# A change to a kernel

A Trainium2 kernel in raw Bass. Each change is traced through the code before it is run; then its result is given, and at the end why.

## The inputs

From the reference program:

~~~python
kernel_name = 'mk_early_fusion_d1_tok_img2048_r4_60660c'
~~~

The reference program's inputs, by name, type and shape:

~~~text
x: float32 [8, 192, 64, 2]
txt: float32 [8, 128, 512]
L0_tok_log_dt: float32 [192]
L0_tok_B_ri: float32 [192, 64, 2]
L0_tok_inv_A_real: float32 [192, 64]
L0_tok_A_imag: float32 [192, 64]
L0_attn_Wq: float32 [512, 512]
L0_attn_Wk: float32 [128, 512]
L0_attn_Wv: float32 [128, 512]
L0_attn_Wo: float32 [512, 512]
L0_attn_bo: float32 [512]
L0_ffn_w_gate: float32 [2048, 512]
L0_ffn_w_up: float32 [2048, 512]
L0_ffn_w_down: float32 [512, 2048]
~~~

## The kernel

This version passes the check below. Parts that the changes do not touch are left out, as marked.

~~~python
import math
from contextlib import ExitStack
import concourse.bass as bass
from concourse import mybir
F32 = mybir.dt.float32
BF16 = mybir.dt.bfloat16
I32 = mybir.dt.int32
ACT = mybir.ActivationFunctionType
ALU = mybir.AluOpType
AX = mybir.AxisListType
NB = 8
NH = 192
NS = 64
L = 512
TXT = 128
SEQ = NH + TXT
ROUND = 1.5 * 2.0 ** 23
TURN = 6.2831850
LN_EPS = 1e-5
class Chain:
    def __init__(self, eng, sem):
        self.eng, self.sem, self.n, self.base = eng, sem, 0, 0
    def __call__(self, ins):
        self.n += 1
        ins.then_inc(self.sem, 1)
        self.eng.wait_ge(self.sem, self.base + self.n)
    def loop(self, start, i, per):
        self.base, self.n = start + i * per, 0
class Mem:
    def __init__(self, nc, phase=""):
        self.nc, self.phase, self.ctx = nc, phase, ExitStack()
    def sb(self, name, shape, dt=F32):
        return self.ctx.enter_context(self.nc.sbuf_tensor(self.phase + name, shape, dt))
    def ps(self, name, shape, dt=F32):
        return self.ctx.enter_context(self.nc.psum_tensor(self.phase + name, shape, dt))
    def sem(self, name):
        return self.ctx.enter_context(self.nc.semaphore(self.phase + name))
def identities(nc, P):
    m = Mem(nc)
    with m.ctx:
        s = m.sem("id_step")
        with nc.Block() as block:
            @block.gpsimd
            def _(pool):
# ... lines 45 to 49 left out
                nc.gpsimd.tensor_copy(P["identb"][:], P["ident"][:]).then_inc(s, 1)
# ... lines 51 to 54 left out
def weights_piece(I, n):
    r = n % 4
    if n < 8:
        return I["w_gate" if n < 4 else "w_up"][512 * r:512 * r + 512, :].rearrange("(i p) f -> p i f", p=128)
    return I["w_down"][128 * r:128 * r + 128, :].rearrange("p (i f) -> p i f", i=4)
def ssm_phase(nc, I, P):
# ... lines 61 to 66 left out
    with m.ctx:
# ... lines 68 to 73 left out
        H0 = P["H0"]
        stg = P["room"][:, 0:16 * L].rearrange("p (t l) -> p t l", l=L)
# ... lines 76 to 93 left out
        PK = [m.ps(f"pk{i}", [128, 512]) for i in range(2)]
# ... lines 95 to 123 left out
        S = lambda i: sm[:, i, :]
# ... lines 125 to 132 left out
        with nc.Block() as block:
            @block.sync
            def _(sp):
# ... lines 136 to 157 left out
            def _(pool):
# ... lines 159 to 185 left out
            def _(dve):
                link = Chain(dve, s_dve)
                tt = nc.vector.tensor_tensor
                ts = nc.vector.tensor_scalar
# ... lines 190 to 285 left out
            def _(act):
# ... lines 287 to 294 left out
                for n, (name, r) in enumerate(aw_rows):
                    act.wait_ge(s_at, n + 1)
                    dst, src = P[name][:, :, 128 * r:128 * r + 128], PK[n % 2][:].rearrange("p (c x) -> p c x", c=4)
                    if name in ("wqT", "wkT"):
                        dst, src = dst.rearrange("p c (e h) -> p c h e", e=16), src.rearrange("p c (h e) -> p c h e", e=16)
# ... lines 300 to 343 left out
            def _(pe):
                T = nc.tensor.transpose
                pe.wait_ge(ld, 16 * 6)
                for j in range(4):
                    src = pA if j < 2 else pBd
# ... lines 349 to 394 left out
        self.sem, self.n = m.sem(name), n
    def this(self, b, k=None):
# ... lines 397 to 399 left out
def give_credits(nc, counts):
    with nc.Block() as block:
        @block.vector
# ... lines 403 to 538 stand in the diff
    TOK = ((0, 96), (96, 96), (192, 128))
    CH = ((0, 128), (192, 128), (128, 64))
    TERMS = 6
    KR = D * TERMS
# ... lines 543 to 545 left out
    NT = GH * SEQ // 128
    m = Mem(nc, "attention_")
    with m.ctx:
        at = [0]
        def carve(*shape):
            n = math.prod(shape)
            part = P["room"][:, at[0]:at[0] + n]
            at[0] += n
            names = "abc"[:len(shape)]
# ... lines 555 to 563 stand in the diff
        qs = [m.sb(f"qs{p}", [KR + 2, GH, SEQ], BF16) for p in range(NP)]
        qsf = [q[:].rearrange("k h t -> k (h t)") for q in qs]
        ks = [m.sb(f"ks{i}", [KR + 2, KVH, SEQ], BF16) for i in range(2)]
# ... lines 567 to 569 left out
        us = [m.sb(f"us{i}", [128, GH * SEQ // 128]) for i in range(2)]
        aT = [m.sb(f"aT{i}", [128, 4, SEQ]) for i in range(2)]
        ho = m.sb("ho", [128, 3, L])
        ST = [m.ps(f"ST{i}", [128, 2, 512]) for i in range(2)]
        R = m.ps("R", [128, 2, 512])
# ... lines 575 to 580 stand in the diff
        c_xp, c_xT = C("x_transposed", 4), C("x_copied", 4)
        c_pj = C("projected", 5)
        c_q1, c_r1, c_q2, c_q3 = C("part1", 5), C("rest1", 5), C("part2", 5), C("part3", 5)
# ... lines 584 to 593 left out
        c_wo, c_h1, c_hs = C("out_projected", 3), C("h1_ready", 3), C("h1_stored", 32)
        give_credits(nc, [c_x, c_r, c_xp, c_xT, c_pj, c_q1, c_r1, c_q2, c_q3, c_vp, c_v, c_kl, c_m, c_mr, c_mt, c_nm, c_s, c_e, c_av,
                          c_oe, c_rc, c_an, c_wo, c_h1, c_hs] + c_qd + c_ql + c_sh + c_os + c_ol + c_ul + c_rs + c_rb)
# ... lines 597 to 604 stand in the diff
            for b in range(NB - 3, NB + 1):
                step(b, b % 2, lambda d: 0 <= b + d < NB)
        def wait_moved(eng, c, b, p, before=0):
            wait(eng, c[p % 2], c[p % 2].this(b, 16 * (p // 2 + 1 - before)))
        def group(b, par, p, d):
            k = (p + d) // NP
            return b + k, (par + k) % 2, (p + d) % NP, k
        with nc.Block() as block:
            @block.sync
            def _(sp):
                def load_x(b):
                    bb = bass.ds(b, 1)
                    wait(sp, c_xp, c_xp.last(b))
                    sp.dma_start(xb[0:96, 0:2, :], xhd[bb, 0:NH, :].rearrange("o (k p) l -> (o p) k l", p=96)).then_inc(c_x.sem, 16)
                    sp.dma_start(xb[:, 2, :], xhd[bb, NH:, :].rearrange("o p l -> (o p) l")).then_inc(c_x.sem, 16)
                def load_residual(b):
                    bb = bass.ds(b, 1)
                    wait(sp, c_hs, c_hs.last(b))
                    sp.dma_start(ho[0:96, 0:2, :], h0d[bb, :, :].rearrange("o (k p) l -> (o p) k l", p=96)).then_inc(c_r.sem, 16)
                    sp.dma_start(ho[:, 2, :], I["txt"][bb, :, :].rearrange("o p l -> (o p) l")).then_inc(c_r.sem, 16)
                def store_h1(b):
                    wait(sp, c_h1, c_h1.this(b))
                    sp.dma_start(h1d[bass.ds(b * SEQ, NH), :].rearrange("(k p) l -> p k l", p=96), ho[0:96, 0:2, :]).then_inc(c_hs.sem, 16)
                    sp.dma_start(h1d[bass.ds(b * SEQ + NH, TXT), :], ho[:, 2, :]).then_inc(c_hs.sem, 16)
                def store_parts(b, n):
                    wait(sp, c_q3, c_q3.this(b, n + 1))
                    if n == 0:
                        wait(sp, c_kl, c_kl.last(b))
                    else:
                        wait(sp, c_ql[n - 1], c_ql[n - 1].last(b))
                    sp.dma_start(D_["parts"][n].rearrange("s x t -> x s t"), qp[:, n, :, :]).then_inc(c_qd[n].sem, 16)
                def load_queries(b, p):
                    wait(sp, c_s, c_s.last(b, 10 * p + 10))
                    wait(sp, c_qd[p + 1], c_qd[p + 1].this(b))
                    src = D_["parts"][p + 1].rearrange("s (e h) t -> s e (h t)", e=D)
                    for r0, r1, part in QSTACK:
                        k = (r1 - r0) // D
                        sp.dma_start(qsf[p][r0:r1, :], src[part:part + 1].to_broadcast([k, D, GH * SEQ])).then_inc(c_ql[p].sem, 16)
                def load_keys(b, par):
                    wait(sp, c_qd[0], c_qd[0].this(b))
                    src = D_["parts"][0].rearrange("s (e g) t -> (s e) (g t)", e=D)
                    for r0, r1, x0 in KSTACK:
                        sp.dma_start(ks[par][r0:r1].rearrange("k g t -> k (g t)"), src[x0:x0 + r1 - r0, :]).then_inc(c_kl.sem, 16)
                def load_shifts(b, p):
                    wait(sp, c_nm, c_nm.this(b, 2 * p + 2))
                    for n, part in enumerate((n1, n2)):
                        if n:
                            wait(sp, c_an, c_an.last(b, p + 1))
                        sp.dma_start(qsf[p][KR + n:KR + n + 1, :].rearrange("o (t x) -> o t x", x=128), part[p % 2][:]).then_inc(c_sh[p].sem, 16)
# ... lines 654 to 658 left out
                def load_outputs(b, par, p, last):
                    if last:
                        wait(sp, c_an, c_an.this(b, p - 1))
                    wait_moved(sp, c_os, b, p)
                    src = D_["outs"][p].rearrange("g (j r) t -> g j r t", j=GRP)
# ... lines 664 to 671 stand in the diff
                        bo, paro, po, ko = group(b, par, p, -2)
                        if has(ko):
                            load_outputs(bo, paro, po, not has(k1))
                        if has(k1):
                            load_shifts(b1, p1)
                        if has(k3):
                            load_queries(b3, p3)
# ... lines 679 to 682 left out
                        if p == 1 and has(2):
                            load_x(b + 2)
                        if p and has(1):
                            store_parts(b + 1, p + 1)
                        if p == 0 and has(1):
                            store_parts(b + 1, 0)
                        if has(-1 if p == 0 else 0):
                            store_outputs(*((b - 1, 3) if p == 0 else (b, p - 1)))
                        if p == 0 and has(1):
# ... lines 692 to 697 stand in the diff
            def _(pe):
                mm = nc.tensor.matmul
                def rows(b, par, p, i):
                    if i == 0:
                        wait(pe, c_ql[p], c_ql[p].this(b))
                        if p == 0:
                            wait(pe, c_kl, c_kl.this(b))
                    wait(pe, c_mr, c_mr.this(b, 10 * p + i))
                    for k in range(2):
                        t = 2 * i + k
                        ins = mm(R[:, k, 0:SEQ], qsf[p][0:KR, 128 * t:128 * t + 128], ks[par][0:KR, 2 * p + t // 10, :], start=True, stop=True)
                    ins.then_inc(c_m.sem, 1)
                def transpose_maxima(b, p):
                    wait(pe, c_mr, c_mr.this(b, 10 * p + 10))
                    wait(pe, c_oe, c_oe.this(b, 2 * p - 4))
                    nc.tensor.transpose(MT, mx[p % 2][:], P["ident"][:]).then_inc(c_mt.sem, 1)
# ... lines 714 to 744 left out
                def transpose_x(b, c, has_before):
                    if c == 0:
                        wait(pe, c_x, c_x.this(b))
                        if has_before:
                            wait(pe, c_h1, c_h1.this(b - 3))
                    else:
                        wait(pe, c_xT, c_xT.this(b, c))
                    for s, (t0, tn) in enumerate(TOK):
                        ins = nc.tensor.transpose(PJ[:, t0:t0 + tn], xb[0:tn, s, 128 * c:128 * c + 128], P["ident"][0:tn, 0:tn])
                    ins.then_inc(c_xp.sem, 1)
                def project(b, n, c, has_before=False):
# ... lines 756 to 768 left out
                def values(b, i):
                    ch, p0 = ((0, 0), (1, 0), (2, 0), (2, 64))[i]
                    if i == 0:
                        wait(pe, c_r1, c_r1.this(b, 3))
                    c0, cn = CH[ch]
                    for c in range(4):
                        ins = mm(PJ[p0:p0 + cn, 128 * ch:128 * ch + 128], xT[:, c, c0:c0 + cn], P["wvT"][:, c, :], start=(c == 0), stop=(c == 3))
                    if i == 3:
                        ins.then_inc(c_vp.sem, 1)
# ... lines 778 to 789 left out
                def step(b, par, has):
                    for p in range(NP):
                        br, parr, pr_, kr = group(b, par, p, 2)
                        bm, parm, pm, km = group(b, par, p, 1)
                        bw, parw, pw, kw = group(b, par, p, -1)
                        W = lambda gp, ch: has(kw) and weighted(bw, parw, pw, gp, ch, has(km))
                        T = lambda c: has(1) and transpose_x(b + 1, c, has(-1))
# ... lines 797 to 799 left out
                        X = lambda: has(km) and transpose_maxima(bm, pm)
                        for unit in range(10):
# ... lines 802 to 843 left out
                            else:
# ... lines 845 to 852 left out
                                elif unit == 4:
                                    W(1, 0), W(1, 1)
                                elif unit == 5:
                                    W(1, 2), O(1, 0), O(1, 1)
                                elif unit == 6:
                                    O(1, 2), O(1, 3)
                                elif unit == 8:
# ... lines 860 to 872 stand in the diff
                def part1(b, n):
                    wait(act, c_qd[n], c_qd[n].last(b))
                    wait(act, c_pj, c_pj.this(b, n + 1))
                    nc.scalar.copy(qp[:, n, 0, :], PJ[:, 0:SEQ]).then_inc(c_q1.sem, 1)
                def part2(b, n):
                    wait(act, c_r1, c_r1.this(b, n + 1))
                    nc.scalar.copy(qp[:, n, 1, :], rr[:]).then_inc(c_q2.sem, 1)
                def values(b, par):
                    wait(act, c_vp, c_vp.this(b))
                    nc.scalar.copy(vt[par][:, :, :, 0:16], PJ[:, 0:384].rearrange("p (s g d) -> p s g d", s=3, g=KVH)).then_inc(c_v.sem, 1)
                def store_inverses(b, p):
                    wait_moved(act, c_rb, b, p, 2)
                    wait(act, c_rc, c_rc.this(b, p + 1))
                    act.dma_start(D_["inverses"][p].rearrange("j (a x) -> (j a) x", x=GH * SEQ // 128), us[p % 2][:]).then_inc(c_rs[p % 2].sem, 16)
                def load_inverses(b, p):
                    wait_moved(act, c_rs, b, p)
                    act.dma_start(sn[p % 2], D_["inverses"][p].unsqueeze(1).to_broadcast([GH, D, SEQ])).then_inc(c_rb[p % 2].sem, 16)
                def copy_outputs(b, p, gp):
# ... lines 891 to 893 left out
                    nc.scalar.copy(os_[p % 2][:, gp, :], OA[:, 0:SEQ]).then_inc(c_oe.sem, 1)
                def step(b, par, has):
                    for p in range(NP):
                        bw, parw, pw, kw = group(b, par, p, -1)
                        O = lambda gp: has(kw) and copy_outputs(bw, pw, gp)
                        T = lambda c: has(1) and copy_x(b + 1, c)
                        A1 = lambda n: has(1) and part1(b + 1, n)
                        A2 = lambda n: has(1) and part2(b + 1, n)
                        for unit in range(10):
                            n = 10 * p + unit
                            if has(0):
# ... lines 905 to 907 left out
                                nc.scalar.activation(pr[p % 2][:, unit // 2, 2 * (unit % 2):2 * (unit % 2) + 2, :],
                                                     ST[n % 2][:, :, 0:SEQ], ACT.Exp).then_inc(c_e.sem, 1)
# ... lines 910 to 928 left out
                            elif p < 3:
# ... lines 930 to 937 left out
                                elif unit == 9 and p == 1 and has(1):
                                    values(b + 1, 1 - par)
                            else:
                                if unit == 2:
                                    O(0)
                                elif unit == 3:
                                    A1(4)
                                elif unit == 4:
# ... lines 946 to 951 stand in the diff
                tt = nc.gpsimd.tensor_tensor
                def part3(b, n):
                    wait(pool, c_q2, c_q2.this(b, n + 1))
                    tt(qp[:, n, 2, :], rr[:], qp[:, n, 1, :], ALU.subtract).then_inc(c_q3.sem, 1)
                def normalise(b, par, p):
                    wait_moved(pool, c_ol, b, p)
                    wait_moved(pool, c_rb, b, p)
                    tt(aT[par][:, p, :], aT[par][:, p, :], sn[p % 2], ALU.mult).then_inc(c_an.sem, 1)
                def step(b, par, has):
                    for p in range(NP):
                        bo, paro, po, ko = group(b, par, p, -2)
                        if has(1):
                            part3(b + 1, p + 1 if p else 0)
                        if has(ko):
# ... lines 966 to 977 stand in the diff
                    tt(rr[:], PJ[:, 0:SEQ], qp[:, n, 0, :], ALU.subtract).then_inc(c_r1.sem, 1)
                def maximum(b, p, i):
                    if i == 0:
                        wait(dve, c_mt, c_mt.this(b, p - 1) if p >= 2 else c_mt.last(b, p + 3))
                    wait(dve, c_m, c_m.this(b, 10 * p + i + 1))
                    nc.vector.reduce_max(mx[p % 2][:, 2 * i:2 * i + 2], R[:, :, 0:SEQ], axis=AX.X).then_inc(c_mr.sem, 1)
                def shifts(b, p):
                    wait(dve, c_mt, c_mt.this(b, p + 1))
                    wait(dve, c_sh[(p - 2) % NP], c_sh[(p - 2) % NP].this(b) if p >= 2 else c_sh[p + 2].last(b))
                    a, c = n1[p % 2], n2[p % 2]
                    nc.vector.tensor_scalar(a[:], MT, -1.0, None, ALU.mult).then_inc(c_nm.sem, 1)
                    wait(dve, c_nm, c_nm.this(b, 2 * p + 1))
                    nc.vector.scalar_tensor_tensor(c[:], MT, -1.0, a[:], ALU.mult, ALU.subtract).then_inc(c_nm.sem, 1)
                def invert(b, p):
                    wait_moved(dve, c_ul, b, p)
                    nc.vector.reciprocal(us[p % 2][:], us[p % 2][:]).then_inc(c_rc.sem, 1)
                def add_residual(b, s):
# ... lines 995 to 998 left out
                    tt(ho[0:tn, s, :], PJ[0:tn, :], ho[0:tn, s, :], ALU.add).then_inc(c_h1.sem, 1)
                def step(b, par, has):
                    for p in range(NP):
                        br, parr, pr_, kr = group(b, par, p, 2)
                        bm, parm, pm, km = group(b, par, p, 1)
                        bo, paro, po, ko = group(b, par, p, -2)
                        for unit in range(10):
                            if has(kr):
                                maximum(br, pr_, unit)
                            if unit == 0 and has(km):
                                shifts(bm, pm)
                            if has(1) and (p, unit) in ((0, 6), (1, 5), (2, 5), (3, 4)):
                                rest1(b + 1, (0, 2, 3, 4)[p])
                            if unit == 5 and has(ko):
                                invert(bo, po)
                            if p == 0 and unit == 9 and has(1):
                                rest1(b + 1, 1)
                            if p == 3 and unit == 7 and has(-1):
# ... lines 1017 to 1022 stand in the diff
    m = Mem(nc, "ffn_")
    with m.ctx:
        two = lambda name, shape, dt=F32: [m.sb(f"{name}{i}", shape, dt) for i in range(2)]
        ha, hf, hc = two("ha", [128, L]), two("hf", [128, L]), two("hc", [128, L])
        xq, xqT = two("xq", [128, L], BF16), two("xqT", [128, 4, 128], BF16)
        stt = two("st", [128, 6])
# ... lines 1029 to 1033 left out
        mh = m.sb("mh", [128, 1])
        dT = m.sb("dT", [128, 16, 512], BF16)
        bo = m.sb("bo", [128, L])
        stg = P["room"][:, 0:4 * 2048].rearrange("p (r f) -> p r f", r=4)
        qb = [m.sb(f"qb{i}", [128, 2048], BF16) for i in range(2)]
        s_bo = m.sem("bias_loaded")
        s_ld = [m.sem(f"down_piece_loaded{r}") for r in range(4)]
        s_r = m.sem("down_rounded_plus")
        s_qm = m.sem("down_clipped_above")
        s_q = m.sem("down_quantised")
        s_t = m.sem("down_transposed")
        s_e = [m.sem("down_copied_dve"), m.sem("down_copied_act")]
# ... lines 1046 to 1073 left out
        with nc.Block() as block:
            @block.sync
            def _(sp):
                def step(t, half, par, has):
                    if has(2):
                        if has(0):
                            sp.wait_ge(c_xq.sem, c_xq.this(t))
                        sp.dma_start(ha[par][:], h1d[bass.ds((t + 2) * 128, 128), :]).then_inc(ca[par].sem, 16)
                        if not has(1):
                            sp.dma_start(bo[:], I["bo"].partition_broadcast(128)).then_inc(s_bo, 16)
                    if has(1) and not has(0):
                        for r in range(4):
                            sp.dma_start(stg[:, r, :].rearrange("p (i f) -> p i f", i=4), weights_piece(I, 8 + r)).then_inc(s_ld[r], 16)
# ... lines 1087 to 1098 left out
            def _(pool):
                nc.gpsimd.memset(mh[:], -0.5)
                pool.wait_ge(s_bo, 16)
                def step(t, half, par, has):
# ... lines 1103 to 1117 left out
            def _(pe):
                mm, T = nc.tensor.matmul, nc.tensor.transpose
# ... lines 1120 to 1132 left out
                def step(t, half, par, has):
# ... lines 1134 to 1182 left out
            def _(act):
# ... lines 1184 to 1189 left out
                        A(hid[par][:, h], hid[par][:, h], ACT.Identity, scale=sc[par][:, IH:IH + 1], bias=P["cst"][:, 0:1]).then_inc(c_ht1.sem, 1)
                    else:
                        act.wait_ge(c_ht1.sem, c_ht1.this(t, k // 2 + 1))
                        A(hq[par][:, h], hid[par][:, h], ACT.Identity, bias=P["cst"][:, 1:2]).then_inc(c_ht2.sem, 1)
# ... lines 1194 to 1196 left out
                def step(t, half, par, has):
# ... lines 1198 to 1224 left out
            def _(dve):
                ts, tt, stn = nc.vector.tensor_scalar, nc.vector.tensor_tensor, nc.vector.scalar_tensor_tensor
                def moments(t, par):
                    dve.wait_ge(c_ab.sem, c_ab.this(t))
                    nc.vector.bn_stats(stt[par][:], ha[par][:]).then_inc(c_ch.sem, 1)
                    dve.wait_ge(c_ch.sem, c_ch.this(t, 1))
                    nc.vector.memset(sc[par][:, VE:VE + 1], LN_EPS)
                    nc.vector.bn_aggr(sc[par][:, MEAN:VAR + 1], stt[par][:]).then_inc(c_ag.sem, 1)
                def normalise_steps(t, par):
                    s = lambda k: sc[par][:, k:k + 1]
                    def link(ins, k):
                        ins.then_inc(c_ch.sem, 1)
                        dve.wait_ge(c_ch.sem, c_ch.this(t, k))
# ... lines 1238 to 1251 left out
                def quantise_down(r):
# ... lines 1253 to 1257 left out
                    ts(qb[r % 2][:], qb[r % 2][:], -1.0, None, ALU.max).then_inc(s_q, 1)
                def copy_down(r):
                    dve.wait_ge(s_t, 2 * r + 1)
                    nc.vector.tensor_copy(dT[:, 0:8, 128 * r:128 * r + 128], PH[0][:]).then_inc(s_e[0], 1)
                def step(t, half, par, has):
                    s = lambda k: sc[par][:, k:k + 1]
                    row_steps, rounding = normalise_steps(t + 1, 1 - par) if has(1) else (None, None)
                    for n in range(4):
                        if has(1) and n == 3:
                            dve.wait_ge(c_xt.sem, c_xt.this(t + 1))
                            ts(xqT[1 - par][:], PX[:, 0:4, :], -128.0, None, ALU.max).then_inc(c_xe.sem, 1)
# ... lines 1269 to 1279 left out
                        if has(-2) and n == 1:
# ... lines 1281 to 1283 left out
                            stn(oo[par][:], PD[:], s(SHD), hf[par][:], ALU.mult, ALU.add).then_inc(c_o.sem, 1)
                    if has(0) and not has(-1):
                        copy_down(3)
                    if has(0):
                        dve.wait_ge(c_mu.sem, c_mu.this(t))
                        nc.vector.tensor_reduce(s(AM2), hid[par][:], axis=AX.X, op=ALU.max, apply_absolute_value=True).then_inc(c_hch.sem, 1)
                        dve.wait_ge(c_hch.sem, c_hch.this(t, 1))
                        ts(s(SH), s(AM2), 1.0 / 127.0, LN_EPS, ALU.mult, ALU.add).then_inc(c_hch.sem, 1)
                        dve.wait_ge(c_hch.sem, c_hch.this(t, 2))
                        nc.vector.reciprocal(s(IH), s(SH)).then_inc(c_ih.sem, 1)
# ... lines 1294 to 1297 left out
def program(nc, I, out):
    P = {}
    h0d = nc.dram_tensor("h0_scratch", (NB, NH, L), F32, kind="Internal").ap()
    xhd = nc.dram_tensor("xh_scratch", (NB, SEQ, L), F32, kind="Internal").ap()
    h1d = nc.dram_tensor("h1_scratch", (NB * SEQ, L), F32, kind="Internal").ap()
    D_ = {"parts": [nc.dram_tensor(f"parts_scratch{n}", (3, 128, SEQ), BF16, kind="Internal").ap() for n in range(5)],
          "outs": [nc.dram_tensor(f"outs_scratch{p}", (2, 128, SEQ), F32, kind="Internal").ap() for p in range(4)],
          "inverses": [nc.dram_tensor(f"inverses_scratch{p}", (8, SEQ), F32, kind="Internal").ap() for p in range(4)]}
    m = Mem(nc)
    with m.ctx:
        P["ident"] = m.sb("ident", [128, 128])
        P["identb"] = m.sb("identb", [128, 128], BF16)
        P["cst"] = m.sb("cst", [128, 3])
        P["ws"] = m.sb("ws", [128, 3])
        P["inv"] = m.sb("inv", [128, 3])
        P["acc"] = m.sb("acc", [128, 3, 4])
        P["st"] = m.sb("st", [128, 24, 6])
        P["room"] = m.sb("room", [128, (16 + NB) * L])
        P["H0"] = P["room"][0:96, 0:16 * L].rearrange("p (t l) -> p t l", l=L)
        P["TX"] = P["room"][:, 16 * L:].rearrange("p (t l) -> p t l", l=L)
        for name, n in (("wqT", 512), ("wkT", 128), ("wvT", 128), ("woT", 512)):
            P[name] = m.sb(name, [128, 4, n])
        identities(nc, P)
# ... lines 1321 to 1327 stand in the diff
         "L0_tok_A_imag": "A_imag", "L0_attn_Wq": "Wq", "L0_attn_Wk": "Wk", "L0_attn_Wv": "Wv", "L0_attn_Wo": "Wo",
         "L0_attn_bo": "bo", "L0_ffn_w_gate": "w_gate", "L0_ffn_w_up": "w_up", "L0_ffn_w_down": "w_down"}
def kernel(**inputs):
# ... lines 1331 to 1344 left out
~~~

## The check

Each version is built for the chip and then run in the instruction-level simulator with its race detector on. The run must end, and the outputs must be finite and agree with the reference within bounds. A version can fail by a data race, a semaphore race, a deadlock, NaN or inf, wrong values, a read of memory that it has not written, or a refusal by the build. The simulator fills memory that was never written with NaN and refuses most reads of bytes that still belong to an earlier tile. The race detector takes semaphore waits and drains, with what follows from them, as order. Queue order serves between TensorE's matmuls and transposes, except in the row-tile case below; on another engine it does not order a compute instruction's write after an earlier compute instruction's read, whatever the distance. It also counts as data races, when nothing orders them, two engines on one PSUM bank and 32-partition quadrant, reads included; two matmuls from different row tiles of one tiling mode into one bank and quadrant; and two Pool instructions in which different Q7 cores both read or both write the same 16 partitions, the cores being counted from each operand's start partition. A wait on an engine's compute instruction covers its earlier compute instructions. Most reads of SBUF or PSUM bytes last written under another tensor's name are refused, padding included.

## Change 1, to the kernel above

~~~diff
--- before.py
+++ after.py
@@ -403,136 +403,6 @@
         def _(dve):
             for c in counts:
                 dve.sem_inc(c.sem, c.n)
-def norm_weights_phase(nc, I, P, h0d, xhd):
-    SLOTS = 6
-    m = Mem(nc, "norm_weights_")
-    with m.ctx:
-        H0, TX = P["H0"], P["TX"]
-        XB = [m.sb(f"XB{i}", [128, 8, L]) for i in range(3)]
-        st = P["st"]
-        mv = m.sb("mv", [128, 24, 2])
-        rs = m.sb("rs", [128, 24])
-        nb = m.sb("nb", [128, 24])
-        mh = m.sb("mh", [128, 24])
-        stg = m.sb("stg", [128, SLOTS, 2048])
-        qb = [m.sb(f"qb{i}", [128, 2048], BF16) for i in range(2)]
-        ones = m.sb("ones", [128, 128])
-        tot = m.sb("tot", [128, 3])
-        PT = [m.ps(f"pt{i}", [128, 16, 128], BF16) for i in range(3)]
-        PM = m.ps("pm", [128, 512])
-        s_st = m.sem("variances_ready")
-        s_bn = m.sem("moments_chain")
-        s_rs = m.sem("rstd_ready")
-        s_p = m.sem("norm_pool")
-        s_x = m.sem("rows_normalised_act")
-        s_x2 = m.sem("rows_normalised_dve")
-        s_nb = m.sem("offsets_ready")
-        s_xo = [m.sem(f"norm_rows_stored{g}") for g in range(3)]
-        s_ho = m.sem("sum_rows_stored")
-        s_ld = [m.sem(f"piece_loaded{r}") for r in range(SLOTS)]
-        s_c = m.sem("chain")
-        s_tot = m.sem("totals_ready")
-        s_pm = m.sem("totals_on_all")
-        s_inv = m.sem("inverse_scales")
-        s_r = m.sem("rounded_plus")
-        s_q = m.sem("quantised")
-        s_t = m.sem("transposed")
-        s_e = m.sem("copied")
-        group = lambda g: (TX, 128) if g == 0 else (H0[:, 8 * g - 8:8 * g, :], 96)
-        rows = lambda dram, g: (dram[:, NH:, :] if g == 0 else dram[:, 96 * g - 96:96 * g, :]).rearrange("c p l -> p c l")
-        with nc.Block() as block:
-            @block.sync
-            def _(sp):
-                for n in range(8):
-                    if n >= SLOTS:
-                        sp.wait_ge(s_q, n - SLOTS + 1)
-                    sp.dma_start(stg[:, n % SLOTS, :].rearrange("p (i f) -> p i f", i=4), weights_piece(I, n)).then_inc(s_ld[n % SLOTS], 16)
-            @block.gpsimd
-            def _(pool):
-                nc.gpsimd.memset(mh[:], -0.5).then_inc(s_p, 1)
-                for k in range(2):
-                    nc.gpsimd.dma_start(h0d[:, 96 * k:96 * k + 96, :].rearrange("c p l -> p c l"), H0[:, 8 * k:8 * k + 8, :]).then_inc(s_ho, 16)
-                pool.wait_ge(s_st, 1)
-                nc.gpsimd.tensor_scalar(rs[:], mv[:, :, 1], LN_EPS, None, ALU.add).then_inc(s_p, 1)
-                pool.wait_ge(s_p, 2)
-                nc.gpsimd.tensor_tensor(rs[:], rs[:], mh[:], ALU.pow).then_inc(s_rs, 1)
-                for g in (2, 0, 1):
-                    if g == 2:
-                        pool.wait_ge(s_x2, 8)
-                    else:
-                        pool.wait_ge(s_x, 8 * g + 8)
-                    nc.gpsimd.dma_start(rows(xhd, g), XB[g][0:group(g)[1]]).then_inc(s_xo[g], 16)
-                for g in range(3):
-                    pool.wait_ge(s_xo[g], 16)
-                pool.wait_ge(s_ho, 32)
-            @block.vector
-            def _(dve):
-                link = Chain(dve, s_c)
-                nc.vector.memset(ones[:], 1.0)
-                nc.vector.reduce_sum(tot[:], P["acc"][:], axis=AX.X).then_inc(s_tot, 1)
-                nc.vector.memset(mv[:], 1.0)
-                dve.wait_ge(s_pm, 1)
-                link(nc.vector.tensor_scalar(P["ws"][:], PM[:, 0:3], 1.0 / (2048 * 512), LN_EPS, ALU.mult, ALU.add))
-                nc.vector.reciprocal(P["inv"][:], P["ws"][:]).then_inc(s_inv, 1)
-                with dve.Fori(0, 16) as t:
-                    nc.vector.bn_stats(st[0:96, bass.ds(t + 8, 1), :], H0[:, bass.ds(t, 1), :]).then_inc(s_bn, 1)
-                dve.wait_ge(s_bn, 16)
-                for t in range(24):
-                    pt = 128 if t < 8 else 96
-                    ins = nc.vector.bn_aggr(mv[0:pt, t, :], st[0:pt, t, :])
-                ins.then_inc(s_st, 1)
-                def quantise(w, r, u):
-                    n = w * 4 + r
-                    dve.wait_ge(s_r, n + 1)
-                    dve.wait_ge(s_t, n + 1)
-                    nc.vector.tensor_scalar(qb[u][:], stg[:, n % SLOTS, :], ROUND, 1.0, ALU.subtract, ALU.min).then_inc(s_q, 1)
-                def copy_out(w, r, u):
-                    dve.wait_ge(s_t, w * 4 + r + 3)
-                    nc.vector.tensor_scalar(P["gT" if w == 0 else "uT"][:, :, 512 * r:512 * r + 512],
-                                            PT[u][:].rearrange("p (c i) x -> p c (i x)", c=4), -1.0, None, ALU.max).then_inc(s_e, 1)
-                quantise(0, 0, 0)
-                dve.wait_ge(s_rs, 1)
-                nc.vector.scalar_tensor_tensor(nb[:], mv[:, :, 0], -1.0, rs[:], ALU.mult, ALU.mult).then_inc(s_nb, 1)
-                for t in range(8):
-                    nc.vector.tensor_scalar(XB[2][0:96, t, :], H0[:, 8 + t, :], mv[0:96, 16 + t, 0:1],
-                                            rs[0:96, 16 + t:17 + t], ALU.subtract, ALU.mult).then_inc(s_x2, 1)
-                for n in range(8):
-                    if n < 7:
-                        quantise((n + 1) // 4, (n + 1) % 4, (n + 1) % 2)
-                    copy_out(n // 4, n % 4, n % 2)
-            @block.scalar
-            def _(act):
-                def round_piece(w, r):
-                    n = w * 4 + r
-                    act.wait_ge(s_ld[n % SLOTS], 16 * (n // SLOTS + 1))
-                    nc.scalar.activation(stg[:, n % SLOTS, :], stg[:, n % SLOTS, :], ACT.Identity,
-                                         scale=P["inv"][:, w:w + 1], bias=P["cst"][:, 0:1]).then_inc(s_r, 1)
-                act.wait_ge(s_inv, 1)
-                for n in range(SLOTS):
-                    round_piece(n // 4, n % 4)
-                act.wait_ge(s_nb, 1)
-                for g in range(2):
-                    src, pt = group(g)
-                    for t in range(8):
-                        n = 8 * g + t
-                        nc.scalar.activation(XB[g][0:pt, t, :], src[:, t, :], ACT.Identity,
-                                             scale=rs[0:pt, n:n + 1], bias=nb[0:pt, n:n + 1]).then_inc(s_x, 1)
-                for n in range(SLOTS, 8):
-                    round_piece(n // 4, n % 4)
-            @block.tensor
-            def _(pe):
-                pe.wait_ge(s_tot, 1)
-                nc.tensor.matmul(PM[:, 0:3], ones[:], tot[:], start=True, stop=True).then_inc(s_pm, 1)
-                for _ in range(2):
-                    nc.tensor.transpose(PT[2][:, 0, :], P["identb"][:], P["identb"][:]).then_inc(s_t, 1)
-                for w in range(2):
-                    with pe.Fori(0, 2) as i:
-                        for u in range(2):
-                            pe.wait_ge(s_q, w * 4 + i * 2 + u + 1)
-                            for c in range(4):
-                                for t in range(4):
-                                    ins = nc.tensor.transpose(PT[u][:, 4 * c + t, :], qb[u][:, 512 * t + 128 * c:512 * t + 128 * c + 128], P["identb"][:])
-                            ins.then_inc(s_t, 1)
 def attention_phase(nc, I, P, h0d, xhd, D_, h1d):
     HEADS, KVH, D, GRP = 32, 8, 16, 4
     NP = KVH // 2
@@ -555,9 +425,9 @@
             return part.rearrange(f"p ({' '.join(names)}) -> p {' '.join(names)}", **dict(zip(names, shape)))
         pr = [carve(5, GRP, SEQ), m.sb("pr1", [128, 5, GRP, SEQ])]
         os_ = [carve(2, SEQ) for _ in range(2)]
-        xT = carve(4, SEQ)
+        xT = m.sb("xT", [128, 4, SEQ])
         sn = [carve(SEQ) for _ in range(2)]
-        vt = [carve(3, KVH, 32), m.sb("vt1", [128, 3, KVH, 32])]
+        vt = [m.sb(f"vt{i}", [128, 3, KVH, 32]) for i in range(2)]
         xb = m.sb("xb", [128, 3, L])
         qp = m.sb("qp", [128, NP + 1, 3, SEQ], BF16)
         rr = m.sb("rr", [128, SEQ])
@@ -575,6 +445,38 @@
         OA = m.ps("OA", [128, 512])
         PJ = m.ps("PJ", [128, 512])
         MT = OA[0:NT, 384:512]
+        SLOTS = 3
+        H0, TX, st = P["H0"], P["TX"], P["st"]
+        stg = pr[1][:].rearrange("p k j t -> p (k j t)")[:, 0:SLOTS * 2048].rearrange("p (n f) -> p n f", n=SLOTS)
+        qb = [t[:].rearrange("p c t -> p (c t)").bitcast(BF16)[:, 0:2048] for t in aT]
+        PT = [t[:].rearrange("p a b -> p (a b)").bitcast(BF16) for t in ST]
+        mv = m.sb("mv", [128, 24, 2])
+        rs = m.sb("rs", [128, 24])
+        nb = m.sb("nb", [128, 24])
+        mh = m.sb("mh", [128, 24])
+        ones = m.sb("ones", [128, 128])
+        tot = m.sb("tot", [128, 3])
+        rsg, nbg = [t[:].rearrange("p (g c) -> p g c", c=NB) for t in (rs, nb)]
+        mvg = mv[:].rearrange("p (g c) v -> p g c v", c=NB)
+        GROUPS = (lambda t: t[:, :, 0], lambda t: t[:, 0, 1:], lambda t: t[:, 1:, 1:])
+        s_bn = m.sem("moments_chain")
+        s_var = m.sem("variances_ready")
+        s_mh = m.sem("exponents_set")
+        s_ve = m.sem("variances_offset")
+        s_rs = m.sem("rstd_ready")
+        s_nb = m.sem("offsets_ready")
+        s_nr = m.sem("rows_normalised")
+        s_ho = m.sem("sum_rows_stored")
+        s_xo = m.sem("norm_rows_stored")
+        s_ld = [m.sem(f"piece_loaded{r}") for r in range(SLOTS)]
+        s_tot = m.sem("totals_ready")
+        s_pm = m.sem("totals_on_all")
+        s_ws = m.sem("scales_ready")
+        s_inv = m.sem("inverse_scales")
+        s_r = m.sem("rounded_plus")
+        s_q = m.sem("quantised")
+        s_t = m.sem("transposed")
+        s_e = m.sem("copied")
         C = lambda name, n: Count(m, name, n)
         each = lambda name, n, k=NP: [C(f"{name}{i}", n) for i in range(k)]
         c_x, c_r = C("x_loaded", 32), C("residual_loaded", 32)
@@ -597,8 +499,7 @@
         def wait(eng, c, value):
             eng.wait_ge(c.sem, value)
         def batches(eng, step):
-            for b in (-1, 0):
-                step(b, b % 2, lambda d: 0 <= b + d < NB)
+            step(0, 0, lambda d: 0 <= d < NB)
             with eng.Fori(0, (NB - 4) // 2) as i:
                 for u in range(2):
                     step(i * 2 + 1 + u, 1 - u, lambda d: True)
@@ -664,8 +565,6 @@
                     sp.dma_start(us[p % 2][:], src[:, :, D, :].rearrange("g j (a x) -> g j a x", x=GH * SEQ // 128)).then_inc(c_ul[p % 2].sem, 16)
                     sp.dma_start(aT[par][:, p, :], src[:, :, 0:D, :]).then_inc(c_ol[p % 2].sem, 16)
                 def step(b, par, has):
-                    if not has(0) and has(1):
-                        load_x(b + 1)
                     for p in range(NP):
                         b3, par3, p3, k3 = group(b, par, p, 3)
                         b1, par1, p1, k1 = group(b, par, p, 1)
@@ -692,6 +591,20 @@
                             store_parts(b + 1, 1)
                     if has(-1):
                         store_h1(b - 1)
+                for k in range(2):
+                    sp.dma_start(h0d[:, 96 * k:96 * k + 96, :].rearrange("c p l -> p c l"), H0[:, 8 * k:8 * k + 8, :]).then_inc(s_ho, 16)
+                store_parts(0, 0)
+                store_parts(0, 1)
+                load_keys(0, 0)
+                load_queries(0, 0)
+                store_parts(0, 2)
+                load_queries(0, 1)
+                store_parts(0, 3)
+                load_shifts(0, 0)
+                load_queries(0, 2)
+                sp.wait_ge(s_xo, 16 * NB)
+                load_x(1)
+                store_parts(0, 4)
                 batches(sp, step)
                 wait(sp, c_hs, c_hs.this(NB - 1))
             @block.tensor
@@ -860,13 +773,40 @@
                                     O(2, 0), O(2, 1)
                                 elif unit == 9:
                                     O(2, 2), O(2, 3)
+                def piece(n):
+                    pe.wait_ge(s_q, n + 1)
+                    if n >= 2:
+                        pe.wait_ge(s_e, n - 1)
+                    for c in range(4):
+                        for t in range(4):
+                            ins = nc.tensor.transpose(PT[n % 2][:, 512 * c + 128 * t:512 * c + 128 * t + 128],
+                                                      qb[n % 2][:, 512 * t + 128 * c:512 * t + 128 * c + 128], P["identb"][:])
+                    ins.then_inc(s_t, 1)
+                pe.wait_ge(s_tot, 1)
+                mm(OA[:, 0:3], ones[:], tot[:], start=True, stop=True).then_inc(s_pm, 1)
+                for c in range(4):
+                    transpose_x(0, c, False)
+                for n in range(3):
+                    for c in range(4):
+                        project(0, n, c)
+                piece(0)
+                for i in range(4):
+                    values(0, i)
+                piece(1)
+                piece(2)
+                for p in range(2):
+                    for unit in range(10):
+                        rows(0, 0, p, unit)
+                        if p == 1 and unit == 0:
+                            transpose_maxima(0, 0)
+                        if unit < 4:
+                            project(0, 3 + p, unit)
+                        elif unit in ((5, 7, 9) if p == 0 else (5, 7)):
+                            piece(3 * p + 3 + (unit - 5) // 2)
+                pe.wait_ge(s_e, 8)
                 batches(pe, step)
             @block.scalar
             def _(act):
-                for v in vt:
-                    nc.scalar.activation(v[:, :, :, 16:32], P["ident"][:, 0:1].unsqueeze(2).unsqueeze(3).to_broadcast([128, 3, KVH, 16]),
-                                         ACT.Copy, scale=0.0, bias=1.0)
-                nc.scalar.activation(P["acc"][:, 0, 0:1], P["cst"][:, 2:3], ACT.Exp)
                 def copy_x(b, c):
                     wait(act, c_xp, c_xp.this(b, c + 1))
                     nc.scalar.copy(xT[:, c, :], PJ[:, 0:SEQ]).then_inc(c_xT.sem, 1)
@@ -946,6 +886,76 @@
                                     A2(4)
                                 elif unit == 5:
                                     O(1)
+                def load_piece(n):
+                    if n >= SLOTS:
+                        act.wait_ge(s_q, n - SLOTS + 1)
+                    act.dma_start(stg[:, n % SLOTS, :].rearrange("p (i f) -> p i f", i=4), weights_piece(I, n)).then_inc(s_ld[n % SLOTS], 16)
+                def round_piece(n):
+                    act.wait_ge(s_ld[n % SLOTS], 16 * (n // SLOTS + 1))
+                    w = n // 4
+                    nc.scalar.activation(stg[:, n % SLOTS, :], stg[:, n % SLOTS, :], ACT.Identity,
+                                         scale=P["inv"][:, w:w + 1], bias=P["cst"][:, 0:1]).then_inc(s_r, 1)
+                def normalise_text(c):
+                    nc.scalar.activation(TX[:, c, :], TX[:, c, :], ACT.Identity, scale=rs[:, c:c + 1], bias=nb[:, c:c + 1]).then_inc(s_nr, 1)
+                def normalise_rows(c):
+                    for k in range(2):
+                        n = NB * (k + 1) + c
+                        nc.scalar.activation(H0[:, NB * k + c, :], H0[:, NB * k + c, :], ACT.Identity,
+                                             scale=rs[0:96, n:n + 1], bias=nb[0:96, n:n + 1]).then_inc(s_nr, 1)
+                    act.wait_ge(s_nr, NB - 1 + 2 * c)
+                    act.dma_start(xhd[c, 0:NH, :].rearrange("(k p) l -> p k l", p=96),
+                                  H0.rearrange("p (k c) l -> p k c l", c=NB)[:, :, c, :]).then_inc(s_xo, 16)
+                for n in range(SLOTS):
+                    load_piece(n)
+                for v in vt:
+                    nc.scalar.activation(v[:, :, :, 16:32], P["ident"][:, 0:1].unsqueeze(2).unsqueeze(3).to_broadcast([128, 3, KVH, 16]),
+                                         ACT.Copy, scale=0.0, bias=1.0)
+                act.wait_ge(s_tot, 1)
+                nc.scalar.activation(P["acc"][:, 0, 0:1], P["cst"][:, 2:3], ACT.Exp)
+                act.wait_ge(s_nb, 1)
+                for c in range(1, 3):
+                    normalise_text(c)
+                for c in range(4):
+                    copy_x(0, c)
+                    normalise_text(c + 3)
+                normalise_text(7)
+                act.wait_ge(s_nr, 7)
+                act.dma_start(xhd[1:, NH:, :].rearrange("c p l -> p c l"), TX[:, 1:, :]).then_inc(s_xo, 16)
+                act.wait_ge(s_inv, 1)
+                round_piece(0)
+                part1(0, 0)
+                part2(0, 0)
+                round_piece(1)
+                part1(0, 1)
+                part2(0, 1)
+                load_piece(3)
+                round_piece(2)
+                part1(0, 2)
+                part2(0, 2)
+                load_piece(4)
+                values(0, 0)
+                load_piece(5)
+                round_piece(3)
+                act.wait_ge(s_nb, 2)
+                act.wait_ge(s_ho, 32)
+                normalise_rows(1)
+                normalise_rows(2)
+                load_piece(6)
+                round_piece(4)
+                part1(0, 3)
+                part2(0, 3)
+                normalise_rows(3)
+                load_piece(7)
+                round_piece(5)
+                normalise_rows(4)
+                normalise_rows(5)
+                round_piece(6)
+                normalise_rows(6)
+                normalise_rows(7)
+                round_piece(7)
+                part1(0, 4)
+                part2(0, 4)
+                act.wait_ge(s_xo, 16 * NB)
                 batches(act, step)
             @block.gpsimd
             def _(pool):
@@ -966,12 +976,24 @@
                             normalise(bo, paro, po)
                         if p == 0 and has(1):
                             part3(b + 1, 1)
+                def rstd(g):
+                    pool.wait_ge(s_var, g + 1)
+                    v, r = GROUPS[g](mvg[:, :, :, 1]), GROUPS[g](rsg)
+                    nc.gpsimd.tensor_scalar(r, v, LN_EPS, None, ALU.add).then_inc(s_ve, 1)
+                    pool.wait_ge(s_ve, g + 1)
+                    tt(r, r, GROUPS[g](mh[:].rearrange("p (g c) -> p g c", c=NB)), ALU.pow).then_inc(s_rs, 1)
+                nc.gpsimd.memset(mh[:], -0.5).then_inc(s_mh, 1)
+                pool.wait_ge(s_mh, 1)
+                rstd(0)
+                rstd(1)
+                part3(0, 0)
+                rstd(2)
+                for n in range(1, 5):
+                    part3(0, n)
                 batches(pool, step)
             @block.vector
             def _(dve):
                 tt = nc.vector.tensor_tensor
-                for k in ks:
-                    nc.vector.memset(k[KR:KR + 2, :, :], 1.0)
                 def rest1(b, n):
                     wait(dve, c_q1, c_q1.this(b, n + 1))
                     wait(dve, c_q3, c_q3.this(b, n))
@@ -1017,6 +1039,80 @@
                                 add_residual(b - 1, 1)
                         if p >= 2 and has(-1):
                             add_residual(b - 1, 2 * p - 4)
+                def moments(t):
+                    nc.vector.bn_stats(st[0:96, t, :], H0[:, t - NB, :]).then_inc(s_bn, 1)
+                def aggregate(ts):
+                    for t in ts:
+                        pt = 128 if t < NB else 96
+                        ins = nc.vector.bn_aggr(mv[0:pt, t, :], st[0:pt, t, :])
+                    ins.then_inc(s_var, 1)
+                def offsets(g):
+                    dve.wait_ge(s_rs, g + 1)
+                    nc.vector.scalar_tensor_tensor(GROUPS[g](nbg), GROUPS[g](mvg[:, :, :, 0]), -1.0, GROUPS[g](rsg), ALU.mult, ALU.mult).then_inc(s_nb, 1)
+                def quantise(n):
+                    dve.wait_ge(s_r, n + 1)
+                    if n >= 2:
+                        dve.wait_ge(s_t, n - 1)
+                    nc.vector.tensor_scalar(qb[n % 2], stg[:, n % SLOTS, :], ROUND, 1.0, ALU.subtract, ALU.min).then_inc(s_q, 1)
+                def copy_out(n):
+                    dve.wait_ge(s_t, n + 1)
+                    r = n % 4
+                    nc.vector.tensor_scalar(P["gT" if n < 4 else "uT"][:, :, 512 * r:512 * r + 512],
+                                            PT[n % 2].rearrange("p (c x) -> p c x", c=4), -1.0, None, ALU.max).then_inc(s_e, 1)
+                nc.vector.memset(mv[:], 1.0).then_inc(s_bn, 1)
+                nc.vector.memset(ones[:], 1.0)
+                nc.vector.reduce_sum(tot[:], P["acc"][:], axis=AX.X).then_inc(s_tot, 1)
+                moments(NB)
+                moments(2 * NB)
+                dve.wait_ge(s_bn, 3)
+                aggregate((0, NB, 2 * NB))
+                aggregate(range(1, NB))
+                dve.wait_ge(s_pm, 1)
+                nc.vector.tensor_scalar(P["ws"][:], OA[:, 0:3], 1.0 / (2048 * 512), LN_EPS, ALU.mult, ALU.add).then_inc(s_ws, 1)
+                dve.wait_ge(s_ws, 1)
+                nc.vector.reciprocal(P["inv"][:], P["ws"][:]).then_inc(s_inv, 1)
+                dve.wait_ge(s_rs, 1)
+                for k in range(3):
+                    t = (NB, 2 * NB, 0)[k]
+                    pt = 96 if t else 128
+                    src = H0[:, t - NB, :] if t else TX[:, 0, :]
+                    ins = nc.vector.tensor_scalar(xb[0:pt, k, :], src, mv[0:pt, t, 0:1], rs[0:pt, t:t + 1], ALU.subtract, ALU.mult)
+                ins.then_inc(c_x.sem, 32)
+                offsets(1)
+                rest = [NB * (k + 1) + c for c in range(1, NB) for k in range(2)]
+                for t in rest[:9]:
+                    moments(t)
+                rest1(0, 0)
+                for t in rest[9:]:
+                    moments(t)
+                dve.wait_ge(s_bn, 17)
+                aggregate(rest)
+                rest1(0, 1)
+                quantise(0)
+                rest1(0, 2)
+                quantise(1)
+                copy_out(0)
+                offsets(2)
+                quantise(2)
+                copy_out(1)
+                copy_out(2)
+                quantise(3)
+                for k in ks:
+                    nc.vector.memset(k[KR:KR + 2, :, :], 1.0)
+                for p in range(2):
+                    for unit in range(10):
+                        maximum(0, p, unit)
+                        if p == 1 and unit == 0:
+                            shifts(0, 0)
+                            copy_out(5)
+                        if unit == 4:
+                            rest1(0, 3 + p)
+                        elif unit in ((5, 7, 9) if p == 0 else (5,)):
+                            quantise((4 if p == 0 else 7) + (unit - 5) // 2)
+                        elif p == 0 and unit in (6, 8):
+                            copy_out(unit // 2)
+                        elif p == 1 and unit in (6, 8):
+                            copy_out(3 + unit // 2)
                 batches(dve, step)
 def ffn_phase(nc, I, P, h1d, out):
     NTI, HID = NB * SEQ // 128, 2048
@@ -1321,7 +1417,6 @@
         ssm_phase(nc, I, P)
         P["gT"] = m.sb("gT", [128, 4, 2048], BF16)
         P["uT"] = m.sb("uT", [128, 4, 2048], BF16)
-        norm_weights_phase(nc, I, P, h0d, xhd)
         attention_phase(nc, I, P, h0d, xhd, D_, h1d)
         ffn_phase(nc, I, P, h1d, out.rearrange("b s l -> (b s) l"))
 NAMES = {"x": "x", "txt": "txt", "L0_tok_log_dt": "log_dt", "L0_tok_B_ri": "B_ri", "L0_tok_inv_A_real": "inv_A",
~~~

### Trace

1. Hunks in order.
- `norm_weights_phase` removed, with its buffers, eight PSUM banks of `PT`/`PM`, and semaphores.
- `xT` and the first `vt` become named tensors, so `sn` in `room` moves.
- New aliases: `stg` on `pr[1]`, `qb` on `aT`, `PT` on `ST`, plus `mv, rs, nb, mh, ones, tot` and new semaphores.
- `batches` starts at step 0.
- `load_x(b+1)` leaves the sync step; a sync prologue is added.
- PE, Activation, Pool and Vector prologues are added; the `vt` ones, the Exp warm-up and the `ks` memsets move.
- The call is removed.

2. Space. Persistent bytes per partition: `room` 49152, four `w?T` 20480, `gT`+`uT` 32768, small ones about 1504, so 103904. Attention: `pr1` 25600, `vt` 6144, `xT` 5120, `xb` 6144, `qp` 9600, `rr` 1280, `qs` 20480, `ks` 10240, `aT` 10240, `ho` 6144, `us` 160, new small ones 1024, so 102176. That is 206080. The left-out `mx`, `n1`, `n2` add 1184 if the shifts are bf16 and about 2200 if fp32: at most about 208300. The Trainium skill (SBUF) gives about 208 KiB, 212992. The removed phase needed 103904 + 49152 (`XB`) + 49152 (`stg`) + 8192 + 1024 = 211424 and built. PSUM is still ST 4, R 2, OA 1, PJ 1 = 8 banks. Space closes.

3. Alias shapes. `pr[1]` holds 5*4*320 = 6400 words, `stg` 6144. `aT` holds 1280 words = 2560 bf16, `qb` takes 2048. `ST` gives 2048 bf16 over two banks; `512 * c + 128 * t` keeps each 128-column transpose within a bank, and a transpose writes its input dtype bf16. All fit and start aligned.

4. Statistics. `s_bn`: memset 1, two moments make 3, and `dve.wait_ge(s_bn, 3)` precedes the first `bn_aggr`, covering the memset of `mv`. `rest` has 14 entries: 3 + 14 = 17, as waited. `s_var` reaches 1 for columns 0, 8, 16, then 2 for 1..7, then 3 for the rest; `GROUPS` select exactly these. Text `st` comes from the earlier phase, which the removed code relied on too; its writer is in left-out lines. Partitions 96.. of row columns hold 1.0 from the memset, so Pool's pow is finite. Pool's chain on `rs` waits `s_ve` at g+1.

5. Is `mv` read by Vector without order after `bn_aggr`? For `xb`, `dve.wait_ge(s_rs, 1)` implies `s_var` 1. `offsets(g)` waits `s_rs` g+1. Closed.

6. `xb` for batch 0: k = 0, 1, 2 take H0[0], H0[8], TX[0], the same rows `load_x` would fetch. Only the last instruction increments `c_x.sem` by 32; a wait on it covers the earlier two. The credit plus 32 stands for the two former DMA increments. `load_x(1)` waits `c_xp.last(1)`, so its DMAs come after the PE has waited on `c_x` and read `xb`. No other increment can meet PE's wait.

7. In-place normalisation. `normalise_text` touches TX[1..7] after `s_nb` 1, while Vector reads only TX[0]. The text count is 2 + 4 + 1 = 7, equal to `act.wait_ge(s_nr, 7)`. Rows: after c, 7 + 2c, equal to `NB - 1 + 2 * c`. Could it overwrite H0 under the `h0d` store or `bn_stats`? `act.wait_ge(s_ho, 32)` and `act.wait_ge(s_nb, 2)` close both. `s_xo` collects 1 + 7 DMAs = 128 = `16 * NB`, waited only at the total. xhd[0] is never written; loads now begin at batch 1. `h0d` is read by `load_residual` after sync's wait on `s_xo`, whose row stores Activation issued after `s_ho`. Ordered.

8. Reuse of `room`: `pr[0]` 0..6400, `os_` to 7680, `sn` to 8320, the last 128 words in TX[0]. Activation writes `pr[0]` only after `act.wait_ge(s_xo, 16 * NB)`, with Vector's reads of H0[0], H0[8] and TX[0] before `s_nb` 2. `os_` and `sn` come later on the same engine.

9. Weight pieces. `load_piece(n)` for n >= 3 waits `s_q` n-2, so `quantise(n-3)` has read the slot. `round_piece(7)` waits `s_ld[1]` 48, after pieces 1, 4, 7. `quantise(n)` waits `s_t` n-1, freeing `qb[n % 2]`; `piece(n)` waits `s_e` n-1, freeing `PT[n % 2]`.

10. Are all eight quantised and copied? Vector quantises 0..3, then 4, 5, 6 at p=0 units 5, 7, 9 and 7 at p=1 unit 5. It copies 0, 1, 2, then 3, 4 at units 6, 8; 5 at p=1 unit 0; 6, 7 at p=1 units 6, 8. PE's pieces: 0, 1, 2; 3, 4, 5; 6, 7. `s_e` reaches 8.

11. Deadlock, first part. Vector `rest1(0, 0)` needs Activation `part1(0, 0)`, which needs `s_inv`, issued earlier. Pool's `part3(0, 0)` needs `part2(0, 0)`. `rest1(0, 1)` needs that. `load_piece(3)` needs `s_q` 1, right after `rest1(0, 1)`. PE `values` needs `c_r1` 3, after `quantise(0)`; `copy_out(1)` needs `piece(1)`, which follows `values`. `load_piece(5)` needs `quantise(2)`: `s_r` 3, already issued, and `offsets(2)`: `s_rs` 3. Pool's `rstd(2)` waits for `aggregate(rest)` and stands behind `part3(0, 0)`. No cycle.

12. Middle. `quantise(4)` needs `round_piece(4)`, after `load_piece(6)` at `s_q` 4. Before it at unit 4, `rest1(0, 3)` needs `part1(0, 3)`, needing PE `project(0, 3, 3)` at unit 3. `load_piece(7)` needs `s_q` 5 (unit 5). `quantise(6)` at unit 9 needs `round_piece(6)`, after `normalise_rows(5)`. `rest1(0, 4)` at p=1 unit 4 needs `round_piece(7)` and PE's project at unit 3; piece 7 is loaded by then. `quantise(7)` follows. Closed.

13. Sync: keys and queries 0, 1 need only `c_q3` up to 3. `load_shifts(0, 0)` needs `c_nm` 2, given at p=1 unit 0, whose `rows(0, 0, 1, 0)` has queries 1 already issued. `s_xo` needs Activation up to `normalise_rows(7)`, before `part1(0, 4)`, which needs nothing further from sync. `store_parts(0, 4)` then completes, and step 0 loads queries 3. The old step -1 work (maxima 0 and 1, shifts 0, queries 0..2) is all present.

14. Reuse of `ST`, `pr[1]`, `aT`: PE waits `s_e` 8 before scores. Activation's Exp into `pr[1]` waits for scores, hence after `quantise(7)`. `aT` is loaded after outputs of those scores. The `ks` memsets precede `copy_out(7)` and touch rows 96, 97 only, apart from the key DMAs.

15. The totals now use OA: Vector reads OA[:, 0:3] before `maximum`, and `transpose_maxima(0, 0)` waits `c_mr` 10, so bank OA has no simultaneous access. The Exp warm-up writes `acc` after `s_tot`, the reduce that reads it. `project`'s waits are left out; its batch-0 order 0, 1, 2, values, 3, 4 is the old one.

16. Every traced chain closes. The riskiest new access is Activation's Exp into `pr[1]` over `stg`, closed by `pe.wait_ge(s_e, 8)`. What remains is exposure to left-out lines and to the `bitcast` views. The forecast is a pass.

Verdict before the run: it passes the check (chance of passing: 80 in 100).

### Result

The version passed the check. It also gave the right result on a Trainium2 chip.

## Why change 1 passed

A near version failed with a data race:

~~~text
RaceCondition: Single-core race (core 0)
WRITE(acc) without proper synchronization with prior op READ(acc) which is DVE instruction #128, but this WRITE is only synchronized with DVE instructions through #125.
Prior Instruction I-6791 : DVE TensorReduce out=[dt.float32@attention_tot_set:[[3, 128], [1, 3]]] in=[dt.float32@acc_set:[[12, 128], [4, 3], [1, 4]]] op=AluOpType.add axis=AxisListType.X  update:S[attention_totals_ready]++1
Current Instruction I-5247 : ACT Activation out=[dt.float32@acc_set:[[12, 128], [1, 1]]] in=[dt.float32@cst_set+2:[[3, 128], [1, 1]], 0, 1, 0] func=ActivationFunctionType.Exp 
Prior Instruction Traceback:
  File 
~~~

From that version to this one (the hunks that bear on the fault; 4 others are left out):

~~~diff
--- before.py
+++ after.py
@@ -808,8 +808,4 @@
             @block.scalar
             def _(act):
-                for v in vt:
-                    nc.scalar.activation(v[:, :, :, 16:32], P["ident"][:, 0:1].unsqueeze(2).unsqueeze(3).to_broadcast([128, 3, KVH, 16]),
-                                         ACT.Copy, scale=0.0, bias=1.0)
-                nc.scalar.activation(P["acc"][:, 0, 0:1], P["cst"][:, 2:3], ACT.Exp)
                 def copy_x(b, c):
                     wait(act, c_xp, c_xp.this(b, c + 1))
~~~

The change merges a whole phase into the attention prologue, so orders once given by the phase boundary now need semaphores. The easiest to lose is on `acc`. Vector reads it in `nc.vector.reduce_sum(tot[:], P["acc"][:], axis=AX.X).then_inc(s_tot, 1)`, and Activation's warm-up `nc.scalar.activation(P["acc"][:, 0, 0:1], P["cst"][:, 2:3], ACT.Exp)` overwrites part of it. In the kernel before the change the read sat in `norm_weights_phase` and the write in the attention block, with a block end between them.

Now both are in one block on two engines. `act.wait_ge(s_tot, 1)` directly before the Exp orders them. The near version had the Exp at the head of the scalar block with no wait. Its message names this pair: an ACT Exp writing `acc`, synchronized with DVE only through #125, against the DVE TensorReduce #128 that increments `attention_totals_ready`. The rule is the check's: between compute instructions of two engines, only waits and drains, with what follows from them, are order.

Other crossings also close, among them `stg`, `qb` and `PT` by `s_q`, `s_t`, `s_e` and `pe.wait_ge(s_e, 8)`; H0, normalised in place, by `act.wait_ge(s_nb, 2)` and `act.wait_ge(s_ho, 32)`; `room` under `pr[0]` by `act.wait_ge(s_xo, 16 * NB)`.

The trace in hindsight. The forecast was right. Step 15 decided it: it named the Exp on `acc` and its order after `s_tot`, though step 16 ranked Exp into `pr[1]` as riskiest. Step 1 is false in "eight PSUM banks of `PT`/`PM`": each of the three `PT` tensors holds 16 × 128 bf16 values, 4 KiB or two banks, and `PM` holds one, which makes seven. Nothing rests on that count, since step 2 counts the banks of the new version separately. The row numbers in step 14 hold, since KR = 16 * 6 = 96. Steps 2, 4 and 15 rested partly on left-out lines (small buffers, the writer of text `st`, the waits of `project`); the pass settles these for the check.

To carry over. When two phases are merged into one block, list each buffer that the old phase read and the new one writes on another engine, a table warm-up's dummy output included, and find the semaphore wait that replaces the block end.
